# A change to a kernel

A Trainium2 kernel in raw Bass. Each change is traced through the code before it is run; then its result is given, and at the end why.

## The inputs

From the reference program:

~~~python
kernel_name = 'mk_macaron_d2_jaxref_r8_7416b0'
~~~

The reference program's inputs, by name, type and shape:

~~~text
L0_attn_x: float32 [4, 1024, 128]
L0_attn_Wq: float32 [128, 128]
L0_attn_bq: float32 [128]
L0_attn_Wk: float32 [128, 128]
L0_attn_bk: float32 [128]
L0_attn_Wv: float32 [128, 128]
L0_attn_bv: float32 [128]
L0_attn_Wo: float32 [128, 128]
L0_attn_bo: float32 [128]
L0_attn_projection: float32 [16, 32, 8]
L0_ffn_expert_sel: float32 [32, 128]
L0_ffn_keys: float32 [32, 128, 64]
L0_ffn_values: float32 [32, 64, 128]
L1_attn_P_q: float32 [16, 128, 64]
L1_attn_P_k: float32 [16, 128, 64]
L1_attn_P_v: float32 [16, 128, 64]
L1_attn_P_o: float32 [16, 128, 64]
L1_ffn_Wg: float32 [128, 8]
L1_ffn_W1: float32 [8, 128, 512]
L1_ffn_b1: float32 [8, 512]
L1_ffn_W2: float32 [8, 512, 128]
L1_ffn_b2: float32 [8, 128]
~~~

## The kernel

This version passes the check below. Parts that the changes do not touch are left out, as marked.

~~~python
from contextlib import ExitStack
from dataclasses import dataclass
from typing import Callable
import concourse.bass as bass
from concourse import mybir
F32 = mybir.dt.float32
F32R = mybir.dt.float32r
BF16 = mybir.dt.bfloat16
I32 = mybir.dt.int32
U32 = mybir.dt.uint32
ALU = mybir.AluOpType
ACT = mybir.ActivationFunctionType
AX = mybir.AxisListType
P = 128
BATCH, SEQ = 4, 1024
T = BATCH * SEQ
NT = T // P
BT = 4
BLK = BT * P
NB = T // BLK
LN_EPS = 1e-5
E0, F0, TOP0 = 32, 64, 4
NF0 = E0 * F0 // P
H0, HD0, FEAT0 = 16, 8, 32
# ... lines 25 to 41 left out
ROWS = E1 * REGION + BLK
# ... lines 43 to 46 left out
class Stage:
    S: dict
    tensor: Callable
    scalar: Callable
    vector: Callable
# ... lines 52 to 57 stand in the diff
    vector: Callable
def build(nc, I, out):
    top = ExitStack()
# ... lines 61 to 73 stand in the diff
    w32_mem = ExitStack()
# ... lines 75 to 78 left out
    hg = sb("hg", [P, 2, BLK], F32)
# ... lines 80 to 84 left out
    HID = 5
    hidden = raw_flat[:, 0:HID * BLK].rearrange("p (s n) -> p s n", n=BLK)
# ... lines 87 to 90 left out
    later = sb("later", [P, T], F32, later_mem)
# ... lines 92 to 94 left out
    ident = sb("ident", [P, P], F32)
    before = sb("before", [P, P], BF16)
# ... lines 97 to 100 left out
    sel32 = sb("sel32", [P, E0], F32)
# ... lines 102 to 105 left out
    kept_nb, kept_rs = sb("kept_nb", [P, NT], F32), sb("kept_rs", [P, NT], F32)
# ... lines 107 to 119 left out
    xn = ed[:, 0]
    oT = ed[:, 1].rearrange("p t d -> p (t d)")
    psum = top.enter_context(nc.psum_tensor("psum", [P, 8, BLK], F32))
    def bank(k):
        return psum[:, k, :]
    def tiles(k):
        return psum[:, k, :].rearrange("p (t d) -> p t d", t=BT)
    def blk(i, n=BLK):
        return bass.ds(i * n, n)
    def spread_gates(pe, dst, i):
        for t in range(BT):
            one = gate[:, bass.ds(i * BT + t, 1), :].rearrange("p a e -> p (a e)")
            for c in range(P // E0):
                last = pe.matmul(dst[c * E0:(c + 1) * E0, t * P:(t + 1) * P], one, ident[:], start=True, stop=True)
        return last
# ... lines 135 to 140 left out
    def ln_step(e, i, k, step, xn_ready, nt=BT):
        xn = ed[:].rearrange("p k t d -> p (k t) d")
# ... lines 143 to 188 left out
        for _ in range(3):
# ... lines 190 to 208 left out
    def split_pe(pe, S, beside=None):
# ... lines 210 to 223 left out
    wo0 = sb("wo0", [P, P], F32, scope)
# ... lines 225 to 251 left out
    k_sum, k_root, rn = (sb(n, [P, BT * H0], F32, scope) for n in ("k_sum", "k_root", "rn"))
    q_norm, q_den, q_num = sb("q_norm", [P, 2, BLK], F32, scope), sb("q_den", [P, BLK], F32, scope), sb("q_num", [P, BLK], F32, scope)
# ... lines 254 to 259 left out
    f_dnh, f_dnl, f_dn = wreg[:, 2, :], wreg[:, 3, :], w32[:, 2, :]
    NV = H1 * DK
    q_h, q_l, k_h, k_l = (wreg[:, 2 + k // 2, (k % 2) * NV:(k % 2 + 1) * NV] for k in range(4))
    v_h, v_l = (wreg[:, 0, k * NV:(k + 1) * NV] for k in range(2))
    o_dn = w32[:, 1, 0:NV]
    def dealt(w):
        return w.rearrange("p (j k e) -> p j k e", j=NF0, e=E0)
    def setup():
        XL = 4
        x_load, w_load, p_load = [sem(f"x_load{k}") for k in range(XL)], sem("w_load"), sem("p_load")
# ... lines 270 to 275 left out
        S = {n: sem("op_" + n) for n in names}
# ... lines 277 to 279 left out
        B_X, B_L, B_P, B_M, B_W, B_V = (0, 1), (2, 3), 4, 5, 6, 7
        HALF = NB // 2
        gtok, left = choice_rooms()
        xT = later[:]
        weights = ((dealt(f_uph), dealt(f_upl), rawU[:].rearrange("p e (j k) -> p j k e", j=NF0)),
                   (f_dnh.rearrange("p (j d) -> p j d", j=NF0), f_dnl.rearrange("p (j d) -> p j d", j=NF0), rawD[:]),
                   (w0[:, 0], w0[:, 1], rawA[:]))
# ... lines 287 to 429 left out
            def normalise(i):
                act.wait_ge(S["set"], i // HALF + 1)
                wait_past(act, S["xT_done"], i - 1)
                for t in range(BT):
                    at = i * BT + t
                    last = act.activation(ed[:, i % 2, t, :], x[:, at, :], ACT.Identity, bias=kept_nb[:, at:at + 1],
                                          scale=kept_rs[:, at:at + 1])
                last.then_inc(S["xn_ready"], 1)
# ... lines 438 to 441 left out
            def squash(i):
                act.wait_ge(S["logit_done"], i + 1)
                wait_past(act, S["gate_set"], i - ROOMS + 1)
                act.activation(gtok[i % ROOMS][:, :, 0:E0], bank(B_L[i % 2])[:, 0:P].rearrange("p (t e) -> p t e", t=BT), ACT.Sigmoid
                               ).then_inc(S["gate_in"], 1)
# ... lines 447 to 492 left out
        def choose(dve, k, parts=(0, 1, 2)):
            if 0 in parts:
                dve.wait_ge(S["gate_in"], k + 1)
            choose_gates(dve, k, S, gtok[k % ROOMS], left, parts)
        def late_dve(dve, i, j):
            if CHOSEN + i < NB and j in (6, 8, 10):
                choose(dve, CHOSEN + i, (j // 2 - 3,))
# ... lines 500 to 533 left out
    GW = E0 + 8 - TOP0
    ROOMS, CHOSEN = 3, 5
    FILL = -1.0
    def product3(pe, dst, wh, wl, i, start=True, stop=True):
# ... lines 538 to 540 left out
    def wait_past(e, semaphore, count):
        if not isinstance(count, int) or count > 0:
            e.wait_ge(semaphore, count)
    def choice_rooms():
        some = row[:].rearrange("p s c w -> p (s c w)")
        rooms = [some[:, a * BT * GW:(a + 1) * BT * GW].rearrange("p (t e) -> p t e", t=BT) for a in range(ROOMS + 1)]
        return rooms[:ROOMS], rooms[ROOMS]
    def choose_gates(dve, k, S, gtok, left, parts=(0, 1, 2)):
# ... lines 549 to 563 left out
            dve.tensor_tensor(gate[:, blk(k, BT), :], gtok[:, :, 0:E0], left[:, :, 0:E0], ALU.subtract).then_inc(S["gate_set"], 1)
# ... lines 565 to 573 left out
    RAW_AT = 2 * P
# ... lines 575 to 605 left out
        raw = found[:, RAW_AT:RAW_AT + BT * E1].rearrange("p (t e) -> p t e", t=BT)
# ... lines 607 to 657 left out
        at = i * BT + t
        last = act.activation(row_of(i)[:, t, :, 0:P], x[:, at:at + 1, :].to_broadcast([P, 2, P]), ACT.Identity,
                              bias=kept_nb[:, at:at + 1], scale=kept_rs[:, at:at + 1])
# ... lines 661 to 777 left out
        act.activation(raw_q, raw_q, ACT.Copy, scale=-LOGIT_SCALE).then_inc(H["q_scaled"], 1)
# ... lines 779 to 797 left out
    MOE_AT = 7
# ... lines 799 to 817 left out
    def gated(ph, ahead, choose_late, nf, up, dn, scale):
        names = ["up_done", "g_done", "g_copied", "hg_done", "hi_done", "lo_dve", "lo_pool", "dn_done", "oT_ready",
                 "back_done", "added", "xn_ready", "xT_done", "xh_done", "xl_done", "step", "blanked"]
        S = {n: sem(f"{ph}_{n}") for n in names}
        B_UP, B_G, B_OUT, B_BACK, B_XT = (0, 1, 3), 2, (4, 7), 5, 6
# ... lines 823 to 850 left out
        def next_xT(pe, i):
            pe.wait_ge(S["xn_ready"], i + 1)
            wait_past(pe, S["xl_done"], i)
            for t in range(BT):
                last = pe.transpose(tiles(B_XT)[:, t, :], xn[:, t, :], ident[:])
            last.then_inc(S["xT_done"], 1)
        def next_high(act, i):
            act.wait_ge(S["xT_done"], i + 1)
            act.activation(xh[:, blk(i)], bank(B_XT), ACT.Copy).then_inc(S["xh_done"], 1)
        def add_residual(dve, i):
            dve.wait_ge(S["back_done"], i + 1)
            xb = x[:, blk(i, BT), :]
            dve.tensor_tensor(xb, xb, tiles(B_BACK), ALU.add).then_inc(S["added"], 1)
        def normalise(dve, i, k):
            if k == 0:
                dve.wait_ge(S["added"], i + 1)
            if k == LN_STEPS - 1 and i > 0:
                dve.wait_ge(S["xT_done"], i)
            ln_step(dve, i, k, S["step"], S["xn_ready"])
        def next_low(dve, i):
            dve.wait_ge(S["xh_done"], i + 1)
            dve.tensor_tensor(xl[:, blk(i)], bank(B_XT), xh[:, blk(i)].bitcast(F32),
                              ALU.subtract).then_inc(S["xl_done"], 1)
        def late_pe(pe):
            next_xT(pe, NB - 1)
        def late_act(act):
            next_high(act, NB - 1)
        def late_dve(dve, n):
            if n == 0:
                add_residual(dve, NB - 1)
            elif n <= LN_STEPS:
                normalise(dve, NB - 1, n - 1)
            elif n == LN_STEPS + 1:
                next_low(dve, NB - 1)
        def tensor(pe):
# ... lines 886 to 898 left out
            def down_product(i, j, at, odd):
                n = i * nf + j
                s = j % SLOTS
                dst = bank(B_OUT[odd])
# ... lines 903 to 937 left out
        def scalar(act):
            def copy_gates(i):
                act.wait_ge(S["g_done"], i + 1)
                wait_past(act, S["hg_done"], (i - 1) * nf)
                act.activation(r[:, i % 2, :], bank(B_G), ACT.Copy).then_inc(S["g_copied"], 1)
# ... lines 943 to 1002 left out
        def gpsimd(pool):
            def low(i, j, first):
# ... lines 1005 to 1008 left out
                pool.tensor_tensor(hl[:, j % SLOTS, :], kept[n % len(kept)], hh[:, j % SLOTS, :].bitcast(F32),
                                   ALU.subtract).then_inc(S["lo_pool"], 1)
# ... lines 1011 to 1015 left out
        def sync(sp):
# ... lines 1017 to 1023 stand in the diff
        if first:
# ... lines 1025 to 1030 stand in the diff
        gtok, left = (r[:, a, 0:BT * GW].rearrange("p (t e) -> p t e", t=BT) for a in range(2))
        B_UP, B_G, B_OUT, B_TURN, B_R = (0, 1, 2), 3, (4, 7), 5, 6
# ... lines 1033 to 1053 left out
        def col(w, j):
# ... lines 1055 to 1060 stand in the diff
                last.then_inc(S["routed"], 1)
            def gates_of(i):
                wait_past(pe, S["g_copied"], i)
                if first:
                    pe.wait_ge(S["gate_set"], i + 1)
                else:
                    pe.wait_ge(ahead["p_kept"], i // (NB // BATCH) + 1)
                spread_gates(pe, bank(B_G), i).then_inc(S["g_done"], 1)
# ... lines 1069 to 1080 stand in the diff
                pe.wait_ge(S["oT_ready"], k + 1)
                wait_past(pe, S["xT_copied"], k)
                if first:
                    pe.wait_ge(S["gate_in"], min(k + 2, NB))
# ... lines 1085 to 1087 left out
            def turn_x(k):
                pe.wait_ge(S["added"], k + 1)
# ... lines 1090 to 1100 left out
            def count(k):
                pe.wait_ge(S["pick_step"], COUNT_AT * (k + 1))
                chosen = m16[:, :, blk(k, BT)].rearrange("p (c e) t -> p e c t", c=2)
                w = 2 * E1 * BT
# ... lines 1105 to 1119 stand in the diff
                    if first and j == ROUTE and i < NB - 1:
                        route(i + 1)
# ... lines 1122 to 1134 left out
            pe.wait_ge(S["g_copied"], NB)
            count_all(pe, S)
        def scalar(act):
# ... lines 1138 to 1144 stand in the diff
                act.activation(oT, bank(B_OUT[k % 2]), ACT.Copy, scale=scale).then_inc(S["oT_ready"], 1)
            def copy_xT(k):
                act.wait_ge(S["xT_done"], k + 1)
                wait_past(act, S["logit_done"], k)
                act.activation(xT, bank(B_TURN), ACT.Copy).then_inc(S["xT_copied"], 1)
            def squash(i):
                act.wait_ge(S["routed"], i + 1)
# ... lines 1152 to 1164 stand in the diff
                        squash(i + 1)
                    for k in blocks_at(i, j, COPY):
                        copy_xT(k)
                    for k in blocks_at(i, j, ROOT):
                        deviation(act, k, S)
# ... lines 1170 to 1176 left out
            if first:
                act.wait_ge(M["split"], E1)
                act.wait_ge(S["gate_set"], NB)
# ... lines 1180 to 1184 left out
        def vector(dve):
            def apply_gates(i, j):
                n = i * nf + j
                dve.wait_ge(S["up_done"], n + 1)
# ... lines 1189 to 1195 stand in the diff
                    last = dve.tensor_tensor(out, raw, gates_now, ALU.mult)
                last.then_inc(S["hid_done"], 1)
            def add_residual(k):
                dve.wait_ge(S["back_done"], k + 1)
                xb = x[:, blk(k, BT), :]
                dve.tensor_tensor(xb, xb, tiles(B_TURN), ALU.add).then_inc(S["added"], 1)
# ... lines 1202 to 1204 left out
            def choose(i, parts=(0, 1, 2)):
# ... lines 1206 to 1216 stand in the diff
                        apply_gates(i, j)
                    if i == 0 and closing:
                        closing.vector(dve, j)
# ... lines 1220 to 1237 left out
            dve.tensor_tensor(L, L, kept_rs[:].unsqueeze(2).to_broadcast([P, NT, E1]), ALU.mult).then_inc(S["logits_scaled"], 1)
            positions(dve, S)
        def gpsimd(pool):
            def paced(k, m):
                return min(nf * (k + 1) + PLACE + 2 + m * nf // 8, NB * nf)
            if first:
                moe_low(pool, M, 0)
            else:
                pool.wait_ge(ahead["blanked"], 16 * (ROWS // BLK))
            for k in range(NB):
# ... lines 1248 to 1253 stand in the diff
        def sync(sp):
            if first:
                moe_load(sp, M)
                sp.wait_ge(S["dn_done"], NB * nf)
                heads_load(sp, H, S)
        S["heads"] = H
        return Stage(S, tensor, scalar, vector, gpsimd, sync)
    UNROLL = SEQ // BLK
    KVN = P + 1 + HPC
    NORMS = 8
    def measure_step(dve, k, n, S):
# ... lines 1265 to 1294 left out
    def deviation(act, k, S):
        act.wait_ge(S["step"], NORMS * k + 2)
        act.activation(rs[:], mv[:, :, 1], ACT.Sqrt, bias=ln_eps[:]).then_inc(S["root"], 1)
# ... lines 1298 to 1303 left out
    def linear_kv(ahead, late):
        names = ("kv_done", "f_done", "biased", "squared", "reduced", "rooted", "n_set", "inv", "spread", "scaled", "f_ready", "cleared",
                 "sums_done", "fin_step", "y_ready", "turned", "kept", "summed", "ks_read", "w_load")
        S = {n: sem(f"a0_{n}") for n in names}
        B_F, B_KV, B_X, B_T = (0, 1, 2), (3, 4), (5, 6), 7
# ... lines 1309 to 1315 left out
        STEPS = NB + UNROLL + 2
# ... lines 1317 to 1385 left out
        def sync(sp):
            sp.wait_ge(ahead["dn_done"], NB * NF0)
            values = I["L0_ffn_values"].rearrange("e (j k) d -> k e j d", j=NF0)
            for k in range(P // E0):
                sp.dma_start(f_dn.rearrange("p (j d) -> p j d", j=NF0)[k * E0:(k + 1) * E0], values[k]
                             ).then_inc(S["w_load"], 16)
            sp.wait_ge(S["w_load"], 16 * (P // E0))
# ... lines 1393 to 1425 left out
            dve.tensor_scalar(kv_flat[:, b, :], bank(B_T)[:, 2 * P:2 * P + 2], YAT_EPS, None, ALU.mult).then_inc(S["ks_read"], 1)
        def end_pe(pe, i):
# ... lines 1428 to 1432 left out
        def end_dve(dve, i):
# ... lines 1434 to 1438 left out
        def vector(dve):
            def bias(i, a):
# ... lines 1441 to 1486 left out
            for i in range(NB + 2):
# ... lines 1488 to 1520 left out
                for b in batch_at(i, KEEP):
                    if b < BATCH - 1:
                        keep(dve, b)
                for b in batch_at(i, SPREAD):
                    if b < BATCH - 2:
                        spread_dve(dve, b)
# ... lines 1527 to 1541 stand in the diff
                product3(pe, bank(B_Q), w0[:, 0, 0], w0[:, 1, 0], i).then_inc(S["q_done"], 1)
# ... lines 1543 to 1550 left out
            def attend(i, k):
                if k == 0:
                    pe.wait_ge(S["relu_done"], NCH * (i + 1))
                    wait_past(pe, S["num_set"], i)
# ... lines 1555 to 1560 left out
                last.then_inc(S["den_done" if k else "num_done"], 1)
# ... lines 1562 to 1611 stand in the diff
                wait_past(act, S["nn_done"], i)
                act.activation(q_sq, bank(B_Q), ACT.Square, bias=bcol[:, 0:1]).then_inc(S["squared"], 1)
            def root(i):
                act.wait_ge(S["nn_done"], i + 1)
                wait_past(act, S["n_set"], i)
                act.activation(q_raw, bank(B_Q), ACT.Sqrt).then_inc(S["rooted"], 1)
            def features(i, c):
                n = i * NCH + c
                act.wait_ge(S["s_done"], n + 1)
# ... lines 1621 to 1664 stand in the diff
                dve.wait_ge(S["num_done"], i + 1)
                wait_past(dve, S["o_ready"], i)
                dve.scalar_tensor_tensor(q_num[:], q_norm[:, i % 2, :], kv_flat[:, i // UNROLL, 0:1], bank(B_NUM), ALU.mult, ALU.add
                                         ).then_inc(S["num_set"], 1)
            def denominator(i):
                dve.wait_ge(S["den_done"], i + 1)
                wait_past(dve, S["d_turned"], i)
                dve.scalar_tensor_tensor(q_den[:], q_norm[:, i % 2, :], kv_flat[:, i // UNROLL, 1:2], bank(B_DEN), ALU.mult, ALU.add
                                         ).then_inc(S["den_step"], 1)
# ... lines 1674 to 1718 stand in the diff
        S = {n: sem(f"{ph}_{n}") for n in names}
        for n in ("x_load", "to_load", "y_sent"):
            S[n] = [sem(f"{ph}_{n}{a}") for a in range(2)]
        return S
    def moe_experts(S, before):
# ... lines 1724 to 1726 left out
        xb = xl[:, 0:4 * BLK].rearrange("p (a k n) -> p a k n", a=2, k=2)
        x_in = row[:].rearrange("p s c w -> p (s c w)")[:, 0:2 * BLK].rearrange("p (a t d) -> p a t d", a=2, t=BT)
        y_row = ed
        gates = gate[:].rearrange("p t e -> p (t e)")
        hid = [r[:, 0, :], r[:, 1, :], gates[:, 0:BLK], gates[:, BLK:]]
        yT = hg[:, 0, :]
        B_UP, B_OUT, B_BACK, B_XT = (0, 1, 2, 3), (4, 7), 5, 6
# ... lines 1734 to 1752 left out
        def sync(sp):
            def rows_from(sp, b):
                first = sp.value_load(row_at[0:1, bass.ds(b.n + 1, 1)], min_val=0, max_val=ROWS - BLK)
                return rows[bass.ds(first, BLK), :].rearrange("(t p) w -> p t w", p=P)
            def one(b):
# ... lines 1758 to 1771 left out
        def tensor(pe):
# ... lines 1773 to 1779 left out
            def up(b, j):
# ... lines 1781 to 1786 left out
                dst, cols = bank(B_UP[j]), slice(j * P, (j + 1) * P)
# ... lines 1788 to 1791 left out
            def down(b, j):
# ... lines 1793 to 1797 left out
                dst, cols = bank(B_OUT[b.odd]), slice(j * P, (j + 1) * P)
# ... lines 1799 to 1809 left out
            def one(b):
# ... lines 1811 to 1844 left out
            def next_high(b):
                act.wait_ge(S["xt_done"], b.n + 1)
                if b.past(2):
                    act.wait_ge(S["up_done"], (b.n - 1) * Q)
                act.activation(xb[:, b.odd, 0], bank(B_XT), ACT.Copy).then_inc(S["xh_done"], 1)
# ... lines 1850 to 1891 left out
            def next_low(b):
                dve.wait_ge(S["xh_done"], b.n + 1)
                dve.tensor_tensor(xb[:, b.odd, 1], bank(B_XT), xb[:, b.odd, 0].bitcast(F32), ALU.subtract
                                  ).then_inc(S["xl_done"], 1)
# ... lines 1896 to 1952 left out
    def moe_combine(before, S, beside=None):
        final = beside is None
        B_XT = (4, 5, 6, 7)
# ... lines 1956 to 1963 left out
        def sync(sp):
            for a in range(2):
                sp.wait_ge(before["y_sent"][a], 16 * BT * ((SPARSE + 1 - a) // 2))
            for i in range(NB):
                wait_past(sp, S["added"], i - AHEAD + 1)
                sp.dma_start(slots[:, 0, i % AHEAD], answers_v[:, 0, blk(i, BT), :]).then_inc(y_in[i % AHEAD], 16)
                sp.dma_start(slots[:, 1, i % AHEAD], answers_v[:, 1, blk(i, BT), :]).then_inc(y_in[i % AHEAD], 16)
# ... lines 1971 to 1984 left out
            def normalise(i):
                for t in range(BT):
                    at = i * BT + t
                    last = act.activation(normal[:, at, :], x[:, at, :], ACT.Identity, bias=v_all[:, at:at + 1],
                                          scale=y_all[:, at:at + 1])
                last.then_inc(S["xn_act"], 1)
# ... lines 1991 to 2049 left out
            def normalise(i):
                for t in range(BT):
                    at = i * BT + t
                    last = dve.tensor_scalar(normal[:, at, :], x[:, at, :], aggr[:, at, 0:1], y_all[:, at:at + 1],
                                             ALU.subtract, ALU.mult)
                last.then_inc(S["xn_dve"], 1)
# ... lines 2056 to 2067 left out
        def gpsimd(pool):
            for i in range(0 if final else NB):
                pool.wait_ge(S["summed"], i + 1)
                xb = x[:, blk(i, BT), :]
                pool.tensor_tensor(xb, xb, slots[:, 0, i % AHEAD], ALU.add).then_inc(S["added"], 1)
# ... lines 2073 to 2082 left out
    def softmax_diagonal(split, used):
        names = ("projected", "out_act", "out_dve", "k_hi", "k_lo", "q_hi", "q_lo", "multiplied", "scored", "mx_done", "diag_in",
                 "exp_done", "own_turned", "arg_set", "all_exp", "inverted", "p_set", "p_kept", "blanked")
        S = {n: sem(f"a1_{n}") for n in names}
# ... lines 2087 to 2169 left out
        def sync(sp):
            blank_rows(sp, S["blanked"])
# ... lines 2172 to 2279 left out
        def end_pe(pe, j):
# ... lines 2281 to 2286 left out
        def end_dve(dve, j):
# ... lines 2288 to 2351 left out
        opening = Beside(open_pe, open_act, open_dve)
        closing = Beside(end_pe, end_act, end_dve)
        return Stage(S, tensor, scalar, vector, gpsimd, sync), opening, closing
    whole = sb("whole", [P, E1], I32)
# ... lines 2356 to 2397 stand in the diff
        split["y_in"] = [sem(f"m0c_y_in{a}") for a in range(4)]
# ... lines 2399 to 2409 stand in the diff
        combine_2 = moe_combine(experts_2.S, last)
# ... lines 2411 to 2416 stand in the diff
                softmax.sync(sp)
                sort_2.sync(sp)
                experts_2.sync(sp)
# ... lines 2420 to 2425 stand in the diff
                softmax.tensor(pe)
                sort_2.tensor(pe)
                experts_2.tensor(pe)
# ... lines 2429 to 2434 stand in the diff
                softmax.scalar(act)
                sort_2.scalar(act)
                experts_2.scalar(act)
# ... lines 2438 to 2443 stand in the diff
                softmax.vector(dve)
                sort_2.vector(dve)
                experts_2.vector(dve)
# ... lines 2447 to 2452 stand in the diff
                softmax.gpsimd(pool)
# ... lines 2454 to 2462 stand in the diff
        'L1_attn_P_k', 'L1_attn_P_v', 'L1_attn_P_o', 'L1_ffn_Wg', 'L1_ffn_W1', 'L1_ffn_b1', 'L1_ffn_W2', 'L1_ffn_b2']
_OUTS = [((BATCH, SEQ, P), 'float32')]
# ... lines 2465 to 2480 left out
~~~

## The check

Each version is built for the chip and then run in the instruction-level simulator with its race detector on. The run must end, and the outputs must be finite and agree with the reference within bounds. A version can fail by a data race, a semaphore race, a deadlock, NaN or inf, wrong values, a read of memory that it has not written, or a refusal by the build. The simulator fills memory that was never written with NaN and refuses most reads of bytes that still belong to an earlier tile. The race detector takes semaphore waits and drains, with what follows from them, as order. Queue order serves between TensorE's matmuls and transposes, except in the row-tile case below; on another engine it does not order a compute instruction's write after an earlier compute instruction's read, whatever the distance. It also counts as data races, when nothing orders them, two engines on one PSUM bank and 32-partition quadrant, reads included; two matmuls from different row tiles of one tiling mode into one bank and quadrant; and two Pool instructions in which different Q7 cores both read or both write the same 16 partitions, the cores being counted from each operand's start partition. A wait on an engine's compute instruction covers its earlier compute instructions. Most reads of SBUF or PSUM bytes last written under another tensor's name are refused, padding included.

## Change 1, to the kernel above

~~~diff
--- before.py
+++ after.py
@@ -52,6 +52,14 @@
     gpsimd: Callable
     sync: Callable
 @dataclass
+class Gates:
+    S: dict
+    route: Callable
+    squash: Callable
+    choose: Callable
+    spread: Callable
+    copy: Callable
+@dataclass
 class Beside:
     tensor: Callable
     scalar: Callable
@@ -61,13 +69,12 @@
     def sb(name, shape, dt, stack=top):
         return stack.enter_context(nc.sbuf_tensor(name, shape, dt))
     held = []
+    free = []
     def sem(name):
+        if free:
+            return free.pop()
         held.append(nc.alloc_semaphore(name))
         return held[-1]
-    def end_phase():
-        nc.clear_and_free_semaphores(list(held))
-        nc.all_engine_barrier()
-        held.clear()
     x = sb("x", [P, NT, P], F32)
     xh = sb("xh", [P, T], F32R)
     xl = sb("xl", [P, T], F32R)
@@ -1017,7 +1024,7 @@
             sp.wait_ge(ahead["consts"], 2)
             blank_rows(sp, S["blanked"])
         return Stage(S, tensor, scalar, vector, gpsimd, sync), Beside(late_pe, late_act, late_dve)
-    def sorted_ffn(ph, nf, up, dn, relu, scale, first=False, ahead=None, closing=None):
+    def sort_sems(ph, first):
         names = ("up_done", "g_done", "g_copied", "hid_done", "dn_done", "oT_ready", "back_done", "added", "step", "root", "scaled",
                  "xT_done", "xT_copied", "logit_done", "r_init", "pick_step", "place_step", "counted", "filled", "tagged", "spaced", "all_counted",
                  "end_step", "logits_scaled", "pos_step", "listed", "sorted", "exp_done")
@@ -1025,6 +1032,29 @@
             names += ("routed", "gate_in", "cleared", "max_done", "top_set", "rest_set", "gate_set")
         S = {n: sem(f"{ph}_{n}") for n in names}
         S["sent"] = [sem(f"{ph}_sent{a}") for a in range(2)]
+        return S
+    def first_gates(S):
+        rooms, left = choice_rooms()
+        gtok = rooms[0]
+        def route(pe, dst):
+            for t in range(BT):
+                last = pe.matmul(dst[:, t * E0:(t + 1) * E0], later[:, blk(t, P)], sel32[:], start=True, stop=True)
+            last.then_inc(S["routed"], 1)
+        def squash(act, src):
+            act.wait_ge(S["routed"], 1)
+            act.activation(gtok[:, :, 0:E0], src[:, 0:P].rearrange("p (t e) -> p t e", t=BT), ACT.Sigmoid).then_inc(S["gate_in"], 1)
+        def choose(dve, parts):
+            if 0 in parts:
+                dve.wait_ge(S["gate_in"], 1)
+            choose_gates(dve, 0, S, gtok, left, parts)
+        def spread(pe, dst):
+            pe.wait_ge(S["gate_set"], 1)
+            spread_gates(pe, dst, 0).then_inc(S["g_done"], 1)
+        def copy(act, src):
+            act.wait_ge(S["g_done"], 1)
+            act.activation(hg[:, 1, :], src, ACT.Copy).then_inc(S["g_copied"], 1)
+        return Gates(S, route, squash, choose, spread, copy)
+    def sorted_ffn(S, nf, up, dn, relu, scale, first=False, ahead=None, closing=None, weights=None, used=()):
         H, M = (heads_sems(), moe_sems()) if first else (None, None)
         ROUTE, SQUASH, CHOICE = 9, 10, (11, 12, 13)
         GATES_AT = nf - 2 if first else nf - 3
@@ -1055,6 +1085,8 @@
             return w[:, j * P:(j + 1) * P]
         def tensor(pe):
             def route(i):
+                if i == 1:
+                    pe.wait_ge(ahead["xl_done"], i + 1)
                 wait_past(pe, S["xT_copied"], i - 1)
                 for t in range(BT):
                     last = pe.matmul(bank(B_TURN)[:, t * E0:(t + 1) * E0], later[:, blk(i * BT + t, P)], sel32[:], start=True, stop=True)
@@ -1069,12 +1101,16 @@
             def up_product(i, j):
                 n = i * nf + j
                 wait_past(pe, S["hid_done"], n - len(B_UP) + 1)
+                if first and j == 0 and i < 2:
+                    pe.wait_ge(ahead["xl_done"], 1 if i == 0 else NB)
                 product3(pe, bank(B_UP[n % len(B_UP)]), col(up[0], j), col(up[1], j), i).then_inc(S["up_done"], 1)
             def down_product(i, j):
                 n = i * nf + j
                 if j == 0:
                     wait_past(pe, S["oT_ready"], i - 1)
                 pe.wait_ge(S["hid_done"], n + 1)
+                if first and n == 0:
+                    pe.wait_ge(weights, 16 * (P // E0))
                 pe.matmul(bank(B_OUT[i % 2]), col(dn, j), hidden[:, n % HID, :], start=(j == 0), stop=(j == nf - 1)
                           ).then_inc(S["dn_done"], 1)
             def back(k):
@@ -1105,15 +1141,13 @@
                 for a, m in enumerate((before, onesb)):
                     last = pe.matmul(bank(B_R)[:, a * w:(a + 1) * w], m[:], chosen, start=True, stop=True)
                 last.then_inc(S["counted"], 1)
-            if first:
-                route(0)
             for i in range(PERIODS):
                 for j in range(nf):
                     if i < NB:
                         up_product(i, j)
                     if i == 0 and closing:
                         closing.tensor(pe, j)
-                    if i == 0 and j == 2:
+                    if not first and i == 0 and j == 2:
                         gates_of(0)
                     for k, m in behind(i, j):
                         down_product(k, m)
@@ -1138,7 +1172,7 @@
             def copy_gates(i):
                 act.wait_ge(S["g_done"], i + 1)
                 wait_past(act, S["hid_done"], (i - 1) * nf)
-                act.activation(hg[:, i % 2, :], bank(B_G), ACT.Copy).then_inc(S["g_copied"], 1)
+                act.activation(hg[:, 1 - i % 2, :], bank(B_G), ACT.Copy).then_inc(S["g_copied"], 1)
             def evacuate(k):
                 act.wait_ge(S["dn_done"], nf * (k + 1))
                 wait_past(act, S["back_done"], k)
@@ -1152,13 +1186,14 @@
                 wait_past(act, S["gate_set"], i)
                 act.activation(gtok[:, :, 0:E0], bank(B_TURN)[:, 0:P].rearrange("p (t e) -> p t e", t=BT), ACT.Sigmoid
                                ).then_inc(S["gate_in"], 1)
-            if first:
-                squash(0)
-            copy_gates(0)
+            if not first:
+                copy_gates(0)
             for i in range(PERIODS):
                 for j in range(nf):
                     if i == 0 and closing:
                         closing.scalar(act, j)
+                    if first and j == MOE_AT and i == 0:
+                        act.wait_ge(ahead["added"], NB)
                     if first and j == MOE_AT and i < E1:
                         moe_high(act, M, i)
                     if first and j == SQUASH and i < NB - 1:
@@ -1189,7 +1224,7 @@
                 if j == 0:
                     dve.wait_ge(S["g_copied"], i + 1)
                 wait_past(dve, S["dn_done"], n - HID + 1)
-                raw, gates_now, out = bank(B_UP[n % len(B_UP)]), hg[:, i % 2, :], hidden[:, n % HID, :]
+                raw, gates_now, out = bank(B_UP[n % len(B_UP)]), hg[:, 1 - i % 2, :], hidden[:, n % HID, :]
                 if relu:
                     last = dve.scalar_tensor_tensor(out, raw, 0.0, gates_now, ALU.max, ALU.mult)
                 else:
@@ -1206,11 +1241,12 @@
                 if 0 in parts:
                     dve.wait_ge(S["gate_in"], i + 1)
                     wait_past(dve, S["step"], NORMS * (i - 1))
+                    if i == 1:
+                        dve.wait_ge(ahead["step"], NORMS * NB)
                 choose_gates(dve, i, S, gtok, left, parts)
             if first:
                 dve.memset(gtok[:, :, E0:], FILL).then_inc(S["cleared"], 1)
                 dve.wait_ge(S["cleared"], 1)
-                choose(0)
             for i in range(PERIODS):
                 for j in range(nf):
                     if i < NB:
@@ -1248,6 +1284,9 @@
                 if first and k + 1 < E1:
                     moe_low(pool, M, k + 1)
                 send_rows(pool, k, S, paced)
+                if k == 0:
+                    for one in used:
+                        pool.sem_clear(one)
             if first:
                 pool.wait_ge(S["spaced"], NB)
                 apart(pool, spare_p).then_inc(S["spaced"], 1)
@@ -1527,15 +1566,34 @@
         return Stage(S, tensor, scalar, vector, gpsimd, sync), end_pe, end_dve
     feat_q = [raw_flat[:, a * NCH * BLK:(a + 1) * NCH * BLK].rearrange("p (c n) -> p c n", c=NCH) for a in range(2)]
     q_sq, r_wide, o_cols, q_raw = r[:, 0, :], r[:, 1, :], hg[:, 0, :], hg[:, 1, :]
-    def linear_q(ahead, end_pe, end_dve):
+    def linear_q(ahead, end_pe, end_dve, gates):
         names = ("q_done", "squared", "nn_done", "rooted", "n_set", "s_done", "relu_done", "num_done", "den_done", "num_set", "den_step",
                  "den_set", "d_turned", "inv", "wide", "w_turned", "o_ready", "y_done", "added", "step", "root", "scaled", "xn_ready",
-                 "xT_done", "xT_out")
+                 "xT_done", "xT_out", "xl_done")
         S = {n: sem(f"a0q_{n}") for n in names}
         B_Q, B_S, B_NUM, B_DEN, B_T, B_XT, B_Y = 0, (1, 2), 3, 4, 5, 6, 7
-        STEPS = NB + 4
+        OWN_STEPS, ROUTE_AT, CHOOSE_AT, SPREAD_AT = NB + 1, NB - 2, NB - 1, NB
         def there(i):
             return 0 <= i < NB
+        def turn_wide(pe, i):
+            pe.wait_ge(S["wide"], i + 1)
+            for t in range(BT):
+                last = pe.transpose(tiles(B_T)[:, t, :], r_wide[:, t * P:(t + 1) * P], ident[:])
+            last.then_inc(S["w_turned"], 1)
+        def project(pe, i):
+            pe.wait_ge(S["o_ready"], i + 1)
+            wait_past(pe, S["added"], i)
+            if i == 0:
+                pe.wait_ge(ahead["ks_read"], BATCH)
+            for t in range(BT):
+                last = pe.matmul(tiles(B_Y)[:, t, :], o_cols[:, t * P:(t + 1) * P], wo0[:], start=True, stop=True)
+            last.then_inc(S["y_done"], 1)
+        def next_xT(pe, i):
+            pe.wait_ge(S["xn_ready"], BT * (i + 1))
+            wait_past(pe, S["xT_out"], i)
+            for t in range(BT):
+                last = pe.transpose(tiles(B_XT)[:, t, :], xn[:, t, :], ident[:])
+            last.then_inc(S["xT_done"], 1)
         def tensor(pe):
             def query(i):
                 wait_past(pe, S["rooted"], i)
@@ -1562,50 +1620,65 @@
             def turn_den(i):
                 pe.wait_ge(S["den_set"], i + 1)
                 wait_past(pe, S["o_ready"], i)
+                if i + 1 == ROUTE_AT:
+                    pe.wait_ge(gates.S["gate_in"], 1)
+                if i + 1 == SPREAD_AT:
+                    pe.wait_ge(gates.S["g_copied"], 1)
                 for t in range(BT):
                     last = pe.transpose(tiles(B_T)[:, t, :], q_den[:, t * P:(t + 1) * P], ident[:])
                 last.then_inc(S["d_turned"], 1)
-            def turn_wide(i):
-                pe.wait_ge(S["wide"], i + 1)
-                for t in range(BT):
-                    last = pe.transpose(tiles(B_T)[:, t, :], r_wide[:, t * P:(t + 1) * P], ident[:])
-                last.then_inc(S["w_turned"], 1)
-            def project(i):
-                pe.wait_ge(S["o_ready"], i + 1)
-                wait_past(pe, S["added"], i)
-                if i == 0:
-                    pe.wait_ge(ahead["ks_read"], BATCH)
-                for t in range(BT):
-                    last = pe.matmul(tiles(B_Y)[:, t, :], o_cols[:, t * P:(t + 1) * P], wo0[:], start=True, stop=True)
-                last.then_inc(S["y_done"], 1)
-            def next_xT(i):
-                pe.wait_ge(S["xn_ready"], BT * (i + 1))
-                wait_past(pe, S["xT_out"], i)
-                for t in range(BT):
-                    last = pe.transpose(tiles(B_XT)[:, t, :], xn[:, t, :], ident[:])
-                last.then_inc(S["xT_done"], 1)
-            for i in range(STEPS):
+            for i in range(OWN_STEPS):
                 if there(i):
                     query(i)
                     features(i, 0)
                 end_pe(pe, i)
                 if there(i - 2):
-                    turn_wide(i - 2)
+                    turn_wide(pe, i - 2)
                 if there(i):
                     features(i, 1)
                     norms(i)
                     features(i, 2)
                 if there(i - 2):
-                    project(i - 2)
+                    project(pe, i - 2)
+                if i == ROUTE_AT:
+                    pe.wait_ge(S["xl_done"], 1)
+                    gates.route(pe, bank(B_T))
+                if i == SPREAD_AT:
+                    gates.spread(pe, bank(B_T))
                 if there(i - 1):
                     attend(i - 1, 0)
                     attend(i - 1, 1)
                 if there(i):
                     features(i, 3)
                 if there(i - 3):
-                    next_xT(i - 3)
+                    next_xT(pe, i - 3)
                 if there(i - 1):
                     turn_den(i - 1)
+        def late_pe(pe, j):
+            if j == 1:
+                turn_wide(pe, NB - 1)
+            if j == 3:
+                project(pe, NB - 1)
+            if j == 5:
+                next_xT(pe, NB - 2)
+            if j == 10:
+                next_xT(pe, NB - 1)
+        def widen(act, i):
+            act.wait_ge(S["inv"], i + 1)
+            wait_past(act, S["w_turned"], i)
+            act.activation(r_wide.rearrange("p (g d) -> p g d", d=HD0), rn[:].unsqueeze(2).to_broadcast([P, BT * H0, HD0]),
+                           ACT.Copy).then_inc(S["wide"], 1)
+        def normalise(act, i):
+            act.wait_ge(S["scaled"], i + 1)
+            wait_past(act, S["xT_done"], i)
+            for t in range(BT):
+                at = i * BT + t
+                act.activation(xn[:, t, :], x[:, at, :], ACT.Identity, bias=kept_nb[:, at:at + 1],
+                               scale=kept_rs[:, at:at + 1]).then_inc(S["xn_ready"], 1)
+        def next_high(act, i):
+            act.wait_ge(S["xT_done"], i + 1)
+            act.activation(xh[:, blk(i)], bank(B_XT), ACT.Copy)
+            act.activation(later[:, blk(i)], bank(B_XT), ACT.Copy).then_inc(S["xT_out"], 1)
         def scalar(act):
             def square(i):
                 act.wait_ge(S["q_done"], i + 1)
@@ -1621,44 +1694,65 @@
                 wait_past(act, S["den_done"], i - 1)
                 act.activation(feat_q[i % 2][:, c, :], bank(B_S[n % len(B_S)]), ACT.Relu, bias=bp_cols[:, c:c + 1]
                                ).then_inc(S["relu_done"], 1)
-            def widen(i):
-                act.wait_ge(S["inv"], i + 1)
-                wait_past(act, S["w_turned"], i)
-                act.activation(r_wide.rearrange("p (g d) -> p g d", d=HD0), rn[:].unsqueeze(2).to_broadcast([P, BT * H0, HD0]),
-                               ACT.Copy).then_inc(S["wide"], 1)
-            def normalise(i):
-                act.wait_ge(S["scaled"], i + 1)
-                wait_past(act, S["xT_done"], i)
-                for t in range(BT):
-                    at = i * BT + t
-                    act.activation(xn[:, t, :], x[:, at, :], ACT.Identity, bias=kept_nb[:, at:at + 1],
-                                   scale=kept_rs[:, at:at + 1]).then_inc(S["xn_ready"], 1)
-            def next_high(i):
-                act.wait_ge(S["xT_done"], i + 1)
-                act.activation(xh[:, blk(i)], bank(B_XT), ACT.Copy)
-                act.activation(later[:, blk(i)], bank(B_XT), ACT.Copy).then_inc(S["xT_out"], 1)
-            for i in range(STEPS):
+            for i in range(OWN_STEPS):
                 if there(i - 2):
-                    widen(i - 2)
+                    widen(act, i - 2)
                 if there(i):
                     square(i)
                     features(i, 0)
                     features(i, 1)
                 if there(i - 4):
-                    next_high(i - 4)
+                    next_high(act, i - 4)
                 if there(i):
                     root(i)
                     features(i, 2)
+                if i == ROUTE_AT:
+                    gates.squash(act, bank(B_T))
+                if i == SPREAD_AT:
+                    act.wait_ge(S["n_set"], NB)
+                    gates.copy(act, bank(B_T))
                 if there(i - 3):
                     deviation(act, i - 3, S)
-                    normalise(i - 3)
+                    normalise(act, i - 3)
                 if there(i):
                     features(i, 3)
+        def late_act(act, j):
+            if j == 0:
+                widen(act, NB - 1)
+            if j == 1:
+                next_high(act, NB - 3)
+            if j == 2:
+                deviation(act, NB - 2, S)
+            if j == 4:
+                normalise(act, NB - 2)
+            if j == 6:
+                next_high(act, NB - 2)
+                deviation(act, NB - 1, S)
+            if j == 9:
+                normalise(act, NB - 1)
+            if j == 11:
+                next_high(act, NB - 1)
         def gpsimd(pool):
             for i in range(NB):
                 pool.wait_ge(S["rooted"], i + 1)
                 wait_past(pool, S["den_set"], i - 1)
                 pool.tensor_scalar(q_norm[:, i % 2, :], q_raw, NORM_EPS, None, ALU.add).then_inc(S["n_set"], 1)
+        def inverse(dve, i):
+            dve.wait_ge(S["d_turned"], i + 1)
+            wait_past(dve, S["wide"], i)
+            dve.reciprocal(rn[:], bank(B_T).rearrange("p (g d) -> p g d", d=HD0)[:, :, 0]).then_inc(S["inv"], 1)
+        def quotient(dve, i):
+            dve.wait_ge(S["num_set"], i + 1)
+            dve.wait_ge(S["w_turned"], i + 1)
+            wait_past(dve, S["y_done"], i)
+            dve.tensor_tensor(o_cols, q_num[:], bank(B_T), ALU.mult).then_inc(S["o_ready"], 1)
+        def add_residual(dve, i):
+            dve.wait_ge(S["y_done"], i + 1)
+            xb = x[:, blk(i, BT), :]
+            dve.tensor_tensor(xb, xb, tiles(B_Y), ALU.add).then_inc(S["added"], 1)
+        def next_low(dve, i):
+            dve.wait_ge(S["xT_out"], i + 1)
+            dve.tensor_tensor(xl[:, blk(i)], later[:, blk(i)], xh[:, blk(i)].bitcast(F32), ALU.subtract).then_inc(S["xl_done"], 1)
         def vector(dve):
             def numerator(i):
                 dve.wait_ge(S["n_set"], i + 1)
@@ -1674,45 +1768,67 @@
                 dve.wait_ge(S["den_step"], 2 * i + 1)
                 dve.scalar_tensor_tensor(q_den[:], q_norm[:, i % 2, :], DEN_MIN, q_den[:], ALU.mult, ALU.max).then_inc(S["den_set"], 1)
                 apart(dve, spare_v).then_inc(S["den_step"], 1)
-            def inverse(i):
-                dve.wait_ge(S["d_turned"], i + 1)
-                wait_past(dve, S["wide"], i)
-                dve.reciprocal(rn[:], bank(B_T).rearrange("p (g d) -> p g d", d=HD0)[:, :, 0]).then_inc(S["inv"], 1)
-            def quotient(i):
-                dve.wait_ge(S["num_set"], i + 1)
-                dve.wait_ge(S["w_turned"], i + 1)
-                wait_past(dve, S["y_done"], i)
-                dve.tensor_tensor(o_cols, q_num[:], bank(B_T), ALU.mult).then_inc(S["o_ready"], 1)
-            def add_residual(i):
-                dve.wait_ge(S["y_done"], i + 1)
-                xb = x[:, blk(i, BT), :]
-                dve.tensor_tensor(xb, xb, tiles(B_Y), ALU.add).then_inc(S["added"], 1)
-            def next_low(i):
-                dve.wait_ge(S["xT_out"], i + 1)
-                dve.tensor_tensor(xl[:, blk(i)], later[:, blk(i)], xh[:, blk(i)].bitcast(F32), ALU.subtract)
-            for i in range(STEPS):
+            for i in range(OWN_STEPS):
                 end_dve(dve, i)
                 if there(i - 2):
-                    inverse(i - 2)
+                    inverse(dve, i - 2)
                 if there(i - 3):
-                    add_residual(i - 3)
+                    add_residual(dve, i - 3)
                     for k in range(2):
                         measure_step(dve, i - 3, k, S)
+                if i == CHOOSE_AT:
+                    dve.wait_ge(S["step"], NORMS * (i - 3) + 2)
+                    gates.choose(dve, (0,))
                 if there(i - 2):
-                    quotient(i - 2)
+                    quotient(dve, i - 2)
                 if there(i - 3):
                     measure_step(dve, i - 3, 2, S)
+                if i == CHOOSE_AT:
+                    gates.choose(dve, (1,))
                 if there(i - 4):
-                    next_low(i - 4)
+                    next_low(dve, i - 4)
+                if i == CHOOSE_AT:
+                    gates.choose(dve, (2,))
                 if there(i - 3):
                     for k in range(3, NORMS):
                         measure_step(dve, i - 3, k, S)
                 if there(i - 1):
                     numerator(i - 1)
                     denominator(i - 1)
+        def late_dve(dve, j):
+            if j == 0:
+                inverse(dve, NB - 1)
+                add_residual(dve, NB - 2)
+                for k in range(2):
+                    measure_step(dve, NB - 2, k, S)
+            if j == 2:
+                quotient(dve, NB - 1)
+                measure_step(dve, NB - 2, 2, S)
+                next_low(dve, NB - 3)
+            if j == 3:
+                for k in range(3, 6):
+                    measure_step(dve, NB - 2, k, S)
+            if j == 4:
+                for k in range(6, NORMS):
+                    measure_step(dve, NB - 2, k, S)
+            if j == 5:
+                add_residual(dve, NB - 1)
+                for k in range(2):
+                    measure_step(dve, NB - 1, k, S)
+            if j == 6:
+                measure_step(dve, NB - 1, 2, S)
+            if j == 7:
+                next_low(dve, NB - 2)
+                for k in range(3, 5):
+                    measure_step(dve, NB - 1, k, S)
+            if j == 8:
+                for k in range(5, NORMS):
+                    measure_step(dve, NB - 1, k, S)
+            if j == 12:
+                next_low(dve, NB - 1)
         def sync(sp):
             pass
-        return Stage(S, tensor, scalar, vector, gpsimd, sync)
+        return Stage(S, tensor, scalar, vector, gpsimd, sync), Beside(late_pe, late_act, late_dve)
     def experts_sems(ph):
         names = ("up_done", "act_done", "hi_done", "lo_done", "dn_done", "xt_done", "xh_done", "xl_done", "w_up", "w_dn",
                  "b1_set", "b2_set", "oT_ready", "back_done", "y_out", "spaced", "weight_step", "weighted")
@@ -2356,42 +2472,17 @@
     iota8 = sb("iota8", [P, E1], F32)
     ffn = dict(nf=NF0, up=(f_uph, f_upl), scale=0.5)
     heads = dict(nf=NF2, up=(v_h, v_l), scale=1.0)
-    def first_half():
+    def program():
         opening, choose_late = setup()
         ffn_1, late = gated("f0", opening.S, choose_late, dn=(f_dnh, f_dnl), **ffn)
         keys, end_pe, end_dve = linear_kv(ffn_1.S, late)
-        queries = linear_q(keys.S, end_pe, end_dve)
-        with nc.Block() as block:
-            @block.sync
-            def _(sp):
-                opening.sync(sp)
-                ffn_1.sync(sp)
-                keys.sync(sp)
-            @block.gpsimd
-            def _(pool):
-                opening.gpsimd(pool)
-                ffn_1.gpsimd(pool)
-                keys.gpsimd(pool)
-                queries.gpsimd(pool)
-            @block.tensor
-            def _(pe):
-                opening.tensor(pe)
-                ffn_1.tensor(pe)
-                keys.tensor(pe)
-                queries.tensor(pe)
-            @block.scalar
-            def _(act):
-                opening.scalar(act)
-                ffn_1.scalar(act)
-                keys.scalar(act)
-                queries.scalar(act)
-            @block.vector
-            def _(dve):
-                opening.vector(dve)
-                ffn_1.vector(dve)
-                keys.vector(dve)
-                queries.vector(dve)
-    def second_half():
+        over = list(held)
+        sort_S = sort_sems("f1", True)
+        began = len(held)
+        queries, q_late = linear_q(keys.S, end_pe, end_dve, first_gates(sort_S))
+        over += held[began:]
+        sort = sorted_ffn(sort_S, dn=f_dn, relu=True, first=True, ahead=queries.S, closing=q_late, weights=keys.S["w_load"], used=over, **ffn)
+        free.extend(over)
         names = ("scaled", "summed", "added", "step", "measured", "gathered", "root", "shifted", "xn_act", "xn_dve", "xT_done", "xh_done",
                  "xl_done")
         split = {n: sem("m0c_" + n) for n in names}
@@ -2399,11 +2490,10 @@
         E = experts_sems("m0e")
         used = [one for n, k in E.items() if n != "y_sent" for one in (k if isinstance(k, list) else [k])] + split["y_in"]
         E2 = dict(E, y_sent=[sem(f"m1e_y_sent{a}") for a in range(2)])
-        sort = sorted_ffn("f1", dn=f_dn, relu=True, first=True, **ffn)
         experts_of = moe_experts(E, sort.S)
-        softmax, opening, closing = softmax_diagonal(split, used)
-        combine = moe_combine(experts_of.S, split, opening)
-        sort_2 = sorted_ffn("a1o", dn=o_dn, relu=False, ahead=softmax.S, closing=closing, **heads)
+        softmax, unit_first, closing = softmax_diagonal(split, used)
+        combine = moe_combine(experts_of.S, split, unit_first)
+        sort_2 = sorted_ffn(sort_sems("a1o", False), dn=o_dn, relu=False, ahead=softmax.S, closing=closing, **heads)
         experts_2 = moe_experts(E2, sort_2.S)
         last = {n: sem("m1c_" + n) for n in ("summed", "added", "stored")}
         last["y_in"] = split["y_in"]
@@ -2411,6 +2501,10 @@
         with nc.Block() as block:
             @block.sync
             def _(sp):
+                opening.sync(sp)
+                ffn_1.sync(sp)
+                keys.sync(sp)
+                queries.sync(sp)
                 sort.sync(sp)
                 experts_of.sync(sp)
                 combine.sync(sp)
@@ -2420,6 +2514,10 @@
                 combine_2.sync(sp)
             @block.tensor
             def _(pe):
+                opening.tensor(pe)
+                ffn_1.tensor(pe)
+                keys.tensor(pe)
+                queries.tensor(pe)
                 sort.tensor(pe)
                 experts_of.tensor(pe)
                 combine.tensor(pe)
@@ -2429,6 +2527,10 @@
                 combine_2.tensor(pe)
             @block.scalar
             def _(act):
+                opening.scalar(act)
+                ffn_1.scalar(act)
+                keys.scalar(act)
+                queries.scalar(act)
                 sort.scalar(act)
                 experts_of.scalar(act)
                 combine.scalar(act)
@@ -2438,6 +2540,10 @@
                 combine_2.scalar(act)
             @block.vector
             def _(dve):
+                opening.vector(dve)
+                ffn_1.vector(dve)
+                keys.vector(dve)
+                queries.vector(dve)
                 sort.vector(dve)
                 experts_of.vector(dve)
                 combine.vector(dve)
@@ -2447,6 +2553,10 @@
                 combine_2.vector(dve)
             @block.gpsimd
             def _(pool):
+                opening.gpsimd(pool)
+                ffn_1.gpsimd(pool)
+                keys.gpsimd(pool)
+                queries.gpsimd(pool)
                 sort.gpsimd(pool)
                 experts_of.gpsimd(pool)
                 combine.gpsimd(pool)
@@ -2454,9 +2564,7 @@
                 sort_2.gpsimd(pool)
                 experts_2.gpsimd(pool)
                 combine_2.gpsimd(pool)
-    first_half()
-    end_phase()
-    second_half()
+    program()
     top.close()
 _INS = ['L0_attn_x', 'L0_attn_Wq', 'L0_attn_bq', 'L0_attn_Wk', 'L0_attn_bk', 'L0_attn_Wv', 'L0_attn_bv', 'L0_attn_Wo',
         'L0_attn_bo', 'L0_attn_projection', 'L0_ffn_expert_sel', 'L0_ffn_keys', 'L0_ffn_values', 'L1_attn_P_q',
~~~

### Trace

1. The diff in order.
 - `Gates` dataclass. `free`: `sem()` may pop a reused semaphore. `end_phase` goes: its clear and its barrier.
 - `sort_sems` split out of `sorted_ffn`. `first_gates`: block 0's routing through `choice_rooms()`, `gate`, `hg[:, 1]`.
 - `sorted_ffn`: waits on `ahead["xl_done"]`, `weights`, `ahead["added"]`, `ahead["step"]`; `hg` parity flipped; `route(0)`, `squash(0)`, `choose(0)` removed; Pool clears `used` after `send_rows(0)`.
 - `linear_q`: 9 own steps, block 0's gates at steps 6, 7 and 8, the tail in `late_*` inside sort period 0.
 - Program: one block, with `over` handed to `free`.

2. Block 0's route, step 6. PE waits `xl_done` 1, incremented by `next_low(0)` at DVE step 4 after `xT_out` 1, so `later` block 0 exists. It writes bank 5. Is the old reader gone? `project(4)` just before waits `o_ready` 5, the quotient's read of bank 5. `turn_den(5)` waits `gate_in` 1 before rewriting. Could ACT and PE lock? `project(4)` needs DVE's `quotient(4)`, which precedes `measure_step(3, 3)`, the one that needs ACT's `deviation(3)` after `squash`. No cycle.

3. Choose, step 7. DVE waits `gate_in` 1 and step 8*4+2=34, so steps 0 and 1 of block 4 are complete if scratch is shared. The next `measure_step(5, 0)` is in step 8, after `inverse(6)` waits `d_turned` 7. PE got there through `den_set` 7, issued by DVE after all choose parts. A write after those reads is ordered.

4. Spread, step 8. PE waits `gate_set` 1 after `project(6)` waited `o_ready` 7, so bank 5 is free. ACT waits `n_set` 8, so Pool has finished reading `q_raw` = `hg[:, 1]`; then it waits `g_done` 1 and copies. `turn_den(7)` waits `g_copied` 1 before bank 5 is rewritten. PE's `next_xT(5)` needs ACT's `normalise(5)`, issued after the copy, and the copy needs only the earlier spread and Pool's `n_set` 8. It closes.

5. Banks at the join. `up_product(0, 0)` writes bank 0, with no `hid_done` wait. Has ACT's `root(7)` read it? `attend(7, 0)` in step 8 waits `relu_done` 32, issued after root(7) on ACT, and a wait covers earlier ones. That covers banks 1 and 2 as well. Bank 4: `down_product(0, 0)` waits `hid_done` 1, behind DVE's `denominator(7)`. Bank 3: `gates_of(1)` at j=14 comes after `o_ready` 8, hence `num_set` 8. Bank 5: `route(1)` at j=9 follows `project(7)` at j=3, which waited `o_ready` 8. Bank 7: `down_product(1, 0)` waits `hid_done` 17, later than `add_residual(7)` at j=5. Bank 6: `up_product(1, 0)` waits `xl_done` 8, past ACT's read at j=11. No initialising write to a bank stands before the sort loops in the printed lines.

6. Tail by hand, nf=16. DVE j=0 `inverse(7)`; ACT j=0 `widen(7)`; PE j=1 turn; DVE j=2 quotient; PE j=3 project; DVE j=5 add. Norm of block 6: steps 0,1 at j=0, ACT deviation j=2, DVE step 2 at j=2, last at j=4, ACT normalise j=4, PE j=5, ACT high j=6, DVE low j=7. Block 7: j=5, ACT 6, DVE 6 to 8, ACT 9, PE 10, ACT 11, DVE 12. Each producer sits at the same or an earlier j. `apply_gates(0, 8)` waits `dn_done` 4, the same five-slot lag the sort always had. `choose(1)` at j=11 waits `ahead["step"]` 64, reached at j=8. No cycle.

7. SBUF at the join. `hidden` slot 4 overlaps `feat_q[1]`; DVE waited `den_done` 8 first. `memset(gtok[:, :, E0:])` hits `r[:, 0]` = `q_sq`, read by PE's norms(7); DVE's `n_set` 8 implies `rooted` 8 and `nn_done` 8. `left` = `r[:, 1]` = `r_wide`: quotient(7) waited `w_turned` 8. `o_cols` = `hg[:, 0]` is overwritten by `copy_gates(1)` after `g_done` 2, later than `project(7)` on PE. `copy_gates(2)` waits `hid_done` 16 before `hg[:, 1]`.

8. Data per block. Up block 0 needs `xl_done` 1; `route(1)` needs 2; everything from i=1 has 8. `f_dn` is read after `weights` 64 = 16*4, the exact total of four DMAs. The Trainium skill's DMA page says only the full count means all landed, and 64 is the full count.

9. Clears. Pool clears after `send_rows(0)`, paced from 16+PLACE+2 upward. Are all waits on `over` past? PE's last is at (1, 0), ACT's at j=11 of period 0, DVE's at j=12, all before `hid_done` 17. SP's last is `w_load` 64, followed by `moe_load`, whose loads the moe_high/moe_low chain should await before Pool passes; those bodies are left out. The wait for `f0_blanked` is also left out.

10. Reuse. `heads_sems()` and `moe_sems()` are allocated before `free.extend`, so they are fresh. First users of popped names come after the sort. Pool's second send follows the clear, and row reuse with two `sent` semaphores would tie ACT, then PE, to it before `dn_done` 128. The exact waits are left out, but the structure orders them.

11. Removed barrier for SP. `moe_load` now runs during the attention. Its targets are left out; the `added` 8 wait stands on ACT, ahead of `moe_high`. Nothing printed shows an overlap.

12. Parity in the second sort. `copy_gates(0)` now writes `hg[:, 1]` before `closing`. Whether softmax's tail uses `hg[:, 1]` is left out; yT uses `hg[:, 0]`.

13. Steps to `end_pe`/`end_dve` now stop at 8. `ks_read` 4 is awaited by `project(0)` at step 2, so the key tail is long done.

14. Forecast. Every printed hand-off has a closing wait. The riskiest new access is Pool's clear of `over`, closed by `up_product(1, 0)` waiting `xl_done` 8 ahead of `hid_done` 17. What remains is unseen: `moe_load`'s target and softmax's use of `hg`. A pass is expected; a data race would be the next likeliest.

Verdict before the run: it passes the check (chance of passing: 70 in 100).

### Result

The version passed the check. It also gave the right result on a Trainium2 chip.

## Why change 1 passed

A near version failed with a semaphore race:

~~~text
SemaphoreRace: Pool (I-19013) clears semaphore 238:a0q_xl_done from 8 to 0 and is not ordered after PE (I-3313)'s wait for it >= 4, which this update can make false again: on hardware the wait may pass before that, after it, or never.
~~~

From that version to this one:

~~~diff
--- before.py
+++ after.py
@@ -1086,5 +1086,6 @@
         def tensor(pe):
             def route(i):
-                pe.wait_ge(ahead["xl_done"], i + 1)
+                if i == 1:
+                    pe.wait_ge(ahead["xl_done"], i + 1)
                 wait_past(pe, S["xT_copied"], i - 1)
                 for t in range(BT):
@@ -1101,6 +1102,6 @@
                 n = i * nf + j
                 wait_past(pe, S["hid_done"], n - len(B_UP) + 1)
-                if first and j == 0:
-                    pe.wait_ge(ahead["xl_done"], i + 1)
+                if first and j == 0 and i < 2:
+                    pe.wait_ge(ahead["xl_done"], 1 if i == 0 else NB)
                 product3(pe, bank(B_UP[n % len(B_UP)]), col(up[0], j), col(up[1], j), i).then_inc(S["up_done"], 1)
             def down_product(i, j):
~~~

The merged block lets Pool run `pool.sem_clear(one)` over `used` in the sort, after `send_rows(0)`, while the other engines are still in it. Every wait on those semaphores must be ordered before the clear.

The easiest place to break is PE's wait on `xl_done`. Here `route` waits only under `if i == 1:`, and `up_product` only under `i < 2`, the second time for `NB`, which is 8. As the count then stands at its final value, later blocks need no wait. `hid_done` 17 depends on `up_done` 17, which follows that wait on PE, and Pool's pacing starts beyond it at 16 + PLACE + 2.

The near version waited `xl_done >= i + 1` in both functions for every block. Value 4 arises in `route(3)`, issued at period 2, j = 9, and in `up_product(3, 0)`; the message names only PE I-3313, likely the earlier. The clear from 8 to 0 is not ordered after it. The rule, from the message: a clear that can make a wait false again must be ordered after that wait.

The trace in hindsight. The forecast was right. Step 9 decided it, with step 14 naming the clear and the `xl_done` 8 wait ahead of `hid_done` 17, exactly the spot where the near version failed. Steps 9, 10, 11 and 12 rested partly on left-out lines: the `moe_load`, `moe_high` and `moe_low` bodies, the wait for `f0_blanked`, the `sent` and `row` waits, the load targets, and softmax's use of `hg`. The pass settles those doubts for the checker, and the chip gave the right result in the run made there.

To carry over. When a change clears semaphores mid-program for reuse, list the last wait of each engine on each of them and check that the clearing engine is ordered after it. Per-block waits on a finished producer can be gathered into one early wait for its final count.
